# A change to a kernel

A Trainium2 kernel in Tile for eight cores. Each change is traced through the code before it is run; then its result is given, and at the end why.

## The inputs

From the reference program:

~~~python
kernel_name = 'mk_macaron_d1_jaxref_r8_110c62'
~~~

The reference program's inputs, by name, type and shape, before any split over the cores:

~~~text
L0_attn_hidden_states: bfloat16 [1, 2048, 128]
L0_attn_Wq: bfloat16 [128, 128]
L0_attn_Wk: bfloat16 [128, 128]
L0_attn_Wv: bfloat16 [128, 128]
L0_attn_Wg: bfloat16 [128, 128]
L0_attn_Wo: bfloat16 [128, 128]
L0_attn_sk_w1: bfloat16 [128, 16]
L0_attn_sk_w2: bfloat16 [16, 256]
L0_attn_sk_b2: bfloat16 [256]
L0_attn_sv_w1: bfloat16 [128, 16]
L0_attn_sv_w2: bfloat16 [16, 256]
L0_attn_sv_b2: bfloat16 [256]
L0_attn_gnorm_w: bfloat16 [32]
L0_ffn_shared_gate: bfloat16 [256, 128]
L0_ffn_shared_up: bfloat16 [256, 128]
L0_ffn_shared_down: bfloat16 [128, 256]
L0_ffn_gate_w: bfloat16 [8, 128, 256]
L0_ffn_up_w: bfloat16 [8, 128, 256]
L0_ffn_down_w: bfloat16 [8, 256, 128]
L0_ffn_router_w: bfloat16 [8, 128]
L0_ffn_routing_bias: bfloat16 [8]
~~~

## The kernel

This version passes the check below.

~~~python
import ml_dtypes
import numpy as np
import concourse.bass as bass
from concourse import mybir
F32 = mybir.dt.float32
F32R = mybir.dt.float32r
BF16 = mybir.dt.bfloat16
F16 = mybir.dt.float16
ALU = mybir.AluOpType
ACT = mybir.ActivationFunctionType
AX = mybir.AxisListType
NCORES = 8
T = 256
D = 128
NE = 9
SH = 8
GROUPS = [list(range(8))]
EXP_LO = float(np.exp(-64.0))
KCOS, KSIN, QCOS, QSIN, B4, B2, ONES, TAB_N = 0, 64, 128, 384, 640, 644, 646, 774
BLK, B4T, CTAB_N = 0, 128, 256
def input_shard_spec():
    return {"L0_attn_hidden_states": (None, ("core_a", "core_b", "hbm"), None)}
def _table():
    half = 16
    inv = (1.0 / 10000.0 ** (np.arange(half, dtype=np.float32) / half)).astype(np.float32)
    tab = np.zeros((NCORES, 128, TAB_N), np.float32)
    p = np.arange(128)
    for r in range(NCORES):
        pos = (r * T + np.arange(T)).astype(np.float32)
        ang = (pos[:, None] * inv[None, :]).astype(np.float32)
        c = np.concatenate([np.cos(ang), np.cos(ang)], 1)
        s = np.concatenate([-np.sin(ang), np.sin(ang)], 1)
        for tt in range(2):
            tab[r, :, KCOS + tt * 32:KCOS + tt * 32 + 32] = c[tt * 128:tt * 128 + 128]
            tab[r, :, KSIN + tt * 32:KSIN + tt * 32 + 32] = s[tt * 128:tt * 128 + 128]
        scale = np.float32(32 ** -0.5)
        tab[r, :, QCOS:QCOS + T] = np.tile(c.T, (4, 1)) * scale
        tab[r, :, QSIN:QSIN + T] = np.tile(s.T, (4, 1)) * scale
        tab[r, :, B4:B4 + 4] = (p[:, None] // 32) == np.arange(4)[None, :]
        tab[r, :, B2:B2 + 2] = (p[:, None] // 64) == np.arange(2)[None, :]
        tab[r, :8, ONES:ONES + 128] = (np.arange(8) < r)[:, None]
    return tab
def _const():
    tab = np.zeros((128, CTAB_N), np.float32)
    p = np.arange(128)
    tab[:, BLK:BLK + 128] = ((p[:, None] // 32) == (p[None, :] // 32)) / 32.0
    tab[:4, B4T:B4T + 128] = np.arange(4)[:, None] == (p[None, :] // 32)
    return tab
def _prefix():
    pre = np.zeros((NCORES, 8, 16, 6, 128), np.float32)
    for r in range(NCORES):
        for p in range(16):
            for g in range(2):
                for h in range(4):
                    pre[r, :r, p, g, 32 * h + 16 * g + p] = 1.0
            for g in range(4):
                for j in range(2):
                    pre[r, :r, p, 2 + g, 64 * j + 16 * g + p] = 1.0
    return pre.reshape(NCORES, 128, 768)
def _select():
    sel = np.zeros((16, 8, 128), np.float32)
    for k in range(16):
        sel[k, k % 8] = 0.5
    return sel.astype(ml_dtypes.bfloat16)
def kernel(tc, ins, outs):
    nc = tc.nc
    f = {k[3:]: v for k, v in ins.items()}
    out = outs[0]
    x_d = f["attn_hidden_states"]
    last = {}
    with (
        tc.sbuf_pool(name="const", bufs=1) as cp,
        tc.sbuf_pool(name="work", bufs=2) as wp,
        tc.psum_pool(name="pm", bufs=1) as pm,
        tc.psum_pool(name="pacc", bufs=1) as pacc,
    ):
        def single(shape, dt, name):
            return cp.tile(shape, dt, name=name)
        turn = [0]
        def bank(name, shape=(128, 512), dt=F32, slot=None):
            if slot is None:
                slot, turn[0] = turn[0], (turn[0] + 1) % 7
            return pm.tile(list(shape), dt, name=name, tag=f"mm{slot}")
        def mm(o, l, r, start=True, stop=True, **kw):
            return nc.tensor.matmul(o, lhsT=l, rhs=r, start=start, stop=stop, skip_group_check=True, **kw)
        E = mybir.EngineType
        by_hand = {E.PE, E.DVE, E.Activation, E.Pool}
        startup = tc.manual_schedule(engines=by_hand)
        startup.__enter__()
        warm = single([128, 1], F32, "warm")
        nc.vector.memset(warm[:], 0.0)
        gate_bf = single([128, 4, 256], BF16, "gate_bf")
        gu = "e h i -> h e i"
        nc.scalar.dma_start(gate_bf[:], f["ffn_gate_w"][0:4].rearrange(gu))
        nc.scalar.activation(warm[:], warm[:], ACT.Silu)
        x_bf = single([128, 2, D], BF16, "x_bf")
        nc.sync.dma_start(x_bf[:], x_d[0].rearrange("(a p) d -> p a d", p=128))
        rw_bf = single([8, D], BF16, "rw_bf")
        nc.sync.dma_start(rw_bf[:], f["ffn_router_w"][:, :])
        rb_bf = single([1, 8], BF16, "rb_bf")
        nc.sync.dma_start(rb_bf[:], f["ffn_routing_bias"][:].unsqueeze(0))
        sg_bf = single([128, 2, D], BF16, "sg_bf")
        su_bf = single([128, 2, D], BF16, "su_bf")
        sd_bf = single([128, 256], BF16, "sd_bf")
        nc.sync.dma_start(sg_bf[:], f["ffn_shared_gate"].rearrange("(p c) h -> p c h", c=2))
        nc.sync.dma_start(su_bf[:], f["ffn_shared_up"].rearrange("(p c) h -> p c h", c=2))
        nc.sync.dma_start(sd_bf[:], f["ffn_shared_down"][:, :])
        sel = single([16, 8, 128], BF16, "sel")
        nc.sync.dma_start(sel[:], nc.inline_tensor(_select(), name="seld")[:, :, :])
        gate = single([128, NE, 256], F32R, "gate")
        up = single([128, NE, 256], F32R, "up")
        down = single([128, NE, 2, D], F32R, "down")
        ident = single([128, 128], F32, "ident")
        nhalf = single([128, 2], F32, "nhalf")
        nc.gpsimd.dma_start(gate[:, 4:8], f["ffn_gate_w"][4:8].rearrange(gu))
        nc.gpsimd.memset(ident[:], 0.0)
        nc.gpsimd.affine_select(out=ident[:], in_=ident[:], compare_op=ALU.not_equal, fill=1.0,
                                            base=0, pattern=[[-1, 128]], channel_multiplier=1)
        nc.gpsimd.memset(nhalf[:], -0.5)
        busy_w = single([128, 512], BF16, "busy_w")
        nc.vector.memset(busy_w[:], 0.0)
        def busy(n, slot=None):
            if n == 0:
                return
            ps = bank("busy", slot=slot)
            for _ in range(n):
                mm(ps[:], busy_w[:, 0:128], busy_w[:])
        busy(8)
        ident_bf = single([128, 128], BF16, "ident_bf")
        ident_h = single([128, 128], F16, "ident_h")
        ones = single([128, 128], F32, "ones")
        nc.vector.memset(ones[:], 1.0)
        ones_bf = single([128, 128], BF16, "ones_bf")
        nc.vector.memset(ones_bf[:], 1.0)
        ones_m = single([128, 128], F32R, "ones_m")
        nc.vector.tensor_scalar(ones_m[:], ones[:], 1.0 / 128, None, ALU.mult)
        nones_m = single([128, 128], F32R, "nones_m")
        nc.vector.tensor_scalar(nones_m[:], ones[:], -1.0 / 128, None, ALU.mult)
        xT0 = wp.tile([128, T], F32R, name="xT0", tag="xr")
        x320 = wp.tile([128, T], F32, name="x320", tag="x32")
        mv = single([128, 2, 2], F32, "mv")
        sts = [wp.tile([128, 6], F32, name=f"st{a}", tag="st") for a in range(2)]
        for a in range(2):
            nc.vector.bn_stats(sts[a][:], x_bf[:, a])
        for a in range(2):
            nc.vector.bn_aggr(mv[:, a], sts[a][:])
        rs = single([128, 2], F32, "rs")
        nc.vector.tensor_scalar(rs[:], mv[:, :, 1], 1e-5, None, ALU.add)
        nc.gpsimd.tensor_tensor(rs[:], rs[:], nhalf[:], op=ALU.pow)
        nc.gpsimd.dma_start(up[:, 0:4], f["ffn_up_w"][0:4].rearrange(gu))
        nc.gpsimd.dma_start(up[:, 4:8], f["ffn_up_w"][4:8].rearrange(gu))
        for lo in (0, 4):
            e = slice(lo, lo + 4)
            nc.gpsimd.dma_start(down[:, e], f["ffn_down_w"][e].rearrange("e (p c) h -> p e c h", c=2))
        nc.vector.tensor_copy(ident_bf[:], ident[:])
        nc.vector.tensor_copy(ident_h[:], ident[:])
        rw32 = single([8, D], F32, "rw32")
        nc.vector.tensor_copy(rw32[:], rw_bf[:])
        for e in range(4):
            nc.scalar.copy(gate[:, e], gate_bf[:, e])
        halves = [slice(0, 128), slice(128, 256)]
        rwT = single([128, 8], F32, "rwT")
        prw = bank("prw")
        nc.tensor.transpose(prw[:, 0:8], rw32[:], ident[0:8, 0:8])
        psh = []
        for i, src in enumerate((sg_bf, su_bf)):
            psh.append(bank(f"psh{i}", (128, 2, 128), BF16))
            for c in range(2):
                nc.tensor.transpose(psh[i][:, c], src[:, c], ident_bf[:])
        nc.vector.tensor_copy(rwT[:], prw[:, 0:8])
        nc.scalar.copy(gate[:, SH].rearrange("h (p c) -> h c p", c=2), psh[0][:])
        xn = single([128, 2, D], F32, "xn")
        pts = []
        for a in range(2):
            nc.vector.tensor_scalar(xn[:, a], x_bf[:, a], mv[:, a, 0:1], rs[:, a:a + 1], ALU.subtract, ALU.mult)
            pts.append(bank(f"pt{a}", (128, 128)))
            nc.tensor.transpose(pts[a][:], xn[:, a], ident[:])
        busy(4)
        nc.scalar.copy(x320[:, halves[0]], pts[0][:])
        nc.vector.tensor_copy(x320[:, halves[1]], pts[1][:])
        nc.vector.tensor_copy(xT0[:, halves[0]], pts[0][:])
        nc.scalar.copy(xT0[:, halves[1]], pts[1][:])
        nc.scalar.activation(up[:, SH].rearrange("h (p c) -> h c p", c=2), psh[1][:], ACT.Copy, scale=0.5)
        ps = bank("psd", (128, 2, 128), BF16)
        for c in range(2):
            nc.tensor.transpose(ps[:, c], sd_bf[:].rearrange("h (p c) -> h c p", c=2)[:, c], ident_bf[:])
        nc.scalar.copy(down[:, SH], ps[:])
        px0 = bank("px0", (128, T), BF16)
        for a in range(2):
            nc.tensor.transpose(px0[:, halves[a]], x_bf[:, a], ident_bf[:])
        x0T = single([128, T], BF16, "x0T")
        nc.vector.tensor_copy(x0T[:], px0[:])
        startup.__exit__(None, None, None)
        def ffn(*args):
            with tc.manual_schedule(engines=by_hand):
                return ffn_body(*args)
        def ffn_body(xT, x32, res, tag, fill):
            lg = bank("lg" + tag)
            for a in range(2):
                mm(lg[:, a * 8:a * 8 + 8], ones_bf[0:1, :], rb_bf[:], start=(a == 0), stop=False)
            for a in range(2):
                mm(lg[:, a * 8:a * 8 + 8], x32[:, halves[a]], rwT[:], start=False)
            sgs = {}
            hhs = {}
            xws = {SH: xT}
            acc = pacc.tile([128, T], F32, name="acc" + tag, tag="acc")
            gs = {}
            def gates(e, act=True):
                g = gs[e] = bank(f"g{tag}{e}")
                for c in range(2):
                    mm(g[:, c * 256:c * 256 + 256], gate[:, e].rearrange("h (p c) -> h c p", c=2)[:, c], xT[:], start=(c == 0))
                if act:
                    silu(e)
            def silu(e):
                sgs[e] = wp.tile([128, 512], F32, name=f"sg{tag}{e}", tag="sg", bufs=NE)
                last["act"] = nc.scalar.activation(sgs[e][:], gs[e][:], ACT.Silu).ins
            def ups(e, split=False):
                u = bank(f"u{tag}{e}")
                for c in range(2):
                    mm(u[:, c * 256:c * 256 + 256], up[:, e].rearrange("h (p c) -> h c p", c=2)[:, c], xws[e][:], start=(c == 0))
                hhs[e] = wp.tile([128, 2, T], F32R, name=f"h{tag}{e}", tag="h", bufs=4)
                if split:
                    for c in range(2):
                        nc.vector.tensor_tensor(hhs[e][:, c], sgs[e][:, c * 256:c * 256 + 256], u[:, c * 256:c * 256 + 256], op=ALU.mult)
                else:
                    nc.vector.tensor_tensor(hhs[e][:].rearrange("p c t -> p (c t)"), sgs[e][:], u[:], op=ALU.mult)
            def downs(e, last_e=False):
                for c in range(2):
                    mm(acc[:], down[:, e, c], hhs[e][:, c], start=False, stop=(last_e and c == 1))
            p = wp.tile([128, 2, 8], F32, name="p" + tag, tag="rp")
            top = wp.tile([128, 2, 8], F32, name="top" + tag, tag="rtop")
            wm = wp.tile([128, 2, 8], F32, name="wm" + tag, tag="rwm")
            sm = wp.tile([128, 2], F32, name="sm" + tag, tag="rsm")
            w = wp.tile([128, 2, 8], F32, name="w" + tag, tag="rw")
            w16 = wp.tile([128, 2, 16], BF16, name="w16" + tag, tag="rw16")
            wT = wp.tile([16, T], BF16, name="wT" + tag, tag="wT")
            nc.scalar.activation(p[:], lg[:, 0:16], ACT.Tanh, scale=0.5)
            gates(SH)
            for a in range(2):
                nc.vector.max(top[:, a], lg[:, a * 8:a * 8 + 8])
            nc.vector.tensor_scalar(p[:], p[:], 1.0, 1e-30, ALU.add, ALU.max)
            for a in range(2):
                nc.vector.scalar_tensor_tensor(wm[:, a], lg[:, a * 8:a * 8 + 8], top[:, a, 1:2], p[:, a], ALU.is_ge, ALU.mult,
                                               accum_out=sm[:, a:a + 1])
            nc.vector.reciprocal(sm[:], sm[:])
            rc = sm[:].unsqueeze(2).to_broadcast([128, 2, 8])
            nc.vector.tensor_tensor(w16[:, :, 0:8], wm[:], rc, op=ALU.mult)
            nc.vector.tensor_tensor(w[:], wm[:], rc, op=ALU.mult)
            nc.vector.tensor_tensor(w16[:, :, 8:16], w[:], w16[:, :, 0:8], op=ALU.subtract)
            gates(0)
            ups(SH)
            for e in range(1, 4):
                gates(e)
            for i, (l, r) in enumerate(res):
                mm(acc[:], l[:], r[:], start=(i == 0), stop=False)
            busy(fill)
            pwT = bank("pwT" + tag, (16, T), BF16)
            for a in range(2):
                nc.tensor.transpose(pwT[:, halves[a]], w16[:, a], ident_bf[:])
            nc.vector.tensor_copy(wT[:], pwT[:])
            gates(4, act=False)
            gates(5, act=False)
            wbs = {}
            def wb(pair):
                b = bank(f"wb{tag}{pair}", (128, 2, 256))
                for j in range(2):
                    mm(b[:, j], sel[:, 2 * pair + j], wT[:], start=(j == 0))
                if pair >= 1:
                    s = wp.tile([128, 2, 256], F32, name=f"wbs{tag}{pair}", tag="wbs", bufs=3)
                    nc.scalar.copy(s[:], b[:])
                    b = s
                wbs[2 * pair] = b[:, 0]
                wbs[2 * pair + 1] = b[:, 1]
            def xw(e):
                t = wp.tile([128, T], F32R, name=f"xw{tag}{e}", tag="xw", bufs=8)
                if e < 2:
                    nc.vector.tensor_tensor(t[:], xT[:].bitcast(F32), wbs[e], op=ALU.mult)
                else:
                    last["pool"] = nc.gpsimd.tensor_tensor(t[:], xT[:].bitcast(F32), wbs[e], op=ALU.mult).ins
                xws[e] = t
            wb(0)
            wb(1)
            for e in range(4):
                xw(e)
            silu(4)
            wb(2)
            xw(4)
            xw(5)
            silu(5)
            ups(0)
            downs(SH)
            ups(1)
            wb(3)
            xw(6)
            xw(7)
            for e in range(2, 8):
                ups(e, split=(e == 7))
                if e in (3, 4):
                    gates(e + 3)
                downs(e - 2)
            downs(6)
            downs(7, last_e=True)
            return acc
        spid = nc.sync.partition_id()
        wa_bf = single([128, 4, D], BF16, "wa_bf")
        for i, n in enumerate(("Wk", "Wv", "Wq", "Wg")):
            nc.sync.dma_start(wa_bf[:, i], f["attn_" + n][:, :])
        w1_bf = single([128, 2, 16], BF16, "w1_bf")
        nc.sync.dma_start(w1_bf[:, 0], f["attn_sk_w1"][:, :])
        nc.sync.dma_start(w1_bf[:, 1], f["attn_sv_w1"][:, :])
        w2_bf = single([16, 2, 256], BF16, "w2_bf")
        nc.sync.dma_start(w2_bf[:, 0], f["attn_sk_w2"][:, :])
        nc.sync.dma_start(w2_bf[:, 1], f["attn_sv_w2"][:, :])
        b2 = single([2, 2, 256], BF16, "b2")
        nc.vector.memset(b2[:], -32.0)
        nc.sync.dma_start(b2[0:1, 0], f["attn_sk_b2"][:].unsqueeze(0))
        nc.sync.dma_start(b2[0:1, 1], f["attn_sv_b2"][:].unsqueeze(0))
        wo_bf = single([128, D], BF16, "wo_bf")
        nc.sync.dma_start(wo_bf[:], f["attn_Wo"][:, :])
        gn_bf = single([128, 1], BF16, "gn_bf")
        for h in range(4):
            nc.sync.dma_start(gn_bf[32 * h:32 * h + 32, :], f["attn_gnorm_w"][:].unsqueeze(1))
        tab = single([128, TAB_N], F32, "tab")
        nc.sync.dma_start(tab[:], nc.inline_tensor(_table(), name="tabd")[bass.ds(spid, 1)].rearrange("o p c -> p (o c)"))
        pre32 = single([128, 6, 128], F32, "pre32")
        nc.sync.dma_start(pre32[:].rearrange("p g c -> p (g c)"),
                          nc.inline_tensor(_prefix(), name="pred")[bass.ds(spid, 1)].rearrange("o p c -> p (o c)"))
        ctab = single([128, CTAB_N], F32, "ctab")
        nc.sync.dma_start(ctab[:], nc.inline_tensor(_const(), name="ctabd")[:, :])
        w12 = single([128, 2, 256], F32R, "w12")
        wa = single([128, 4, D], F32R, "wa")
        wqs = single([128, D], F32R, "wqs")
        wog = single([128, D], F32R, "wog")
        w1T = single([16, 2, 128], BF16, "w1T")
        acc1 = ffn(xT0, x320, [(ident_bf, x0T)], "f1", 1)
        with tc.issue_after(last["act"]):
            nc.scalar.preload_act_table_set("natural_log_exp_and_others")
        with tc.issue_after(last["pool"]):
            nc.gpsimd.tensor_copy(wa[:], wa_bf[:])
            sw = wa_bf[:, 2].rearrange("p (h s d) -> p h s d", h=4, s=2)
            dw = wqs[:].rearrange("p (h s d) -> p h s d", h=4, s=2)
            for i in range(2):
                nc.gpsimd.tensor_copy(dw[:, :, i], sw[:, :, 1 - i])
            gn = single([128, 1], F32, "gn")
            nc.gpsimd.tensor_copy(gn[:], gn_bf[:])
            nc.gpsimd.tensor_tensor(wog[:], wo_bf[:], gn[:].to_broadcast([128, 128]), op=ALU.mult)
            tri = single([128, 128], F32, "tri")
            nc.gpsimd.memset(tri[:], 1.0)
            nc.gpsimd.affine_select(out=tri[:], in_=tri[:], compare_op=ALU.is_ge, fill=0.0,
                                    base=0, pattern=[[1, 128]], channel_multiplier=-1)
            tri_bf = single([128, 128], BF16, "tri_bf")
            nc.gpsimd.tensor_copy(tri_bf[:], tri[:])
            pre_r = single([128, 6, 128], F32R, "pre_r")
            nc.gpsimd.tensor_copy(pre_r[:], pre32[:])
            mone = single([8, 128], F32R, "mone")
            nc.gpsimd.tensor_copy(mone[:], tab[0:8, ONES:ONES + 128])
            neg = single([128, 2, 128], BF16, "neg")
            nc.gpsimd.memset(neg[:], 0.0)
            nc.gpsimd.affine_select(out=neg[:], in_=neg[:], compare_op=ALU.is_ge, fill=-1e30,
                                    base=0, pattern=[[0, 2], [1, 128]], channel_multiplier=-1)
            ctab_r = single([128, CTAB_N], F32R, "ctab_r")
            nc.gpsimd.tensor_copy(ctab_r[:], ctab[:])
            Hvf = [single([128, 2, 4, 32], F32R, f"Hvf{a}") for a in range(2)]
            eps_row = single([1, T], F32R, "eps_row")
            nc.gpsimd.tensor_scalar(eps_row[:], tab[0:1, 0:T], 0.0, 128e-5, ALU.mult, ALU.add)
            zero = single([128, 256], F32, "zero")
            nc.gpsimd.memset(zero[:], 0.0)
            for a in range(2):
                nc.gpsimd.tensor_copy(Hvf[a][:].rearrange("p c g d -> p (c g d)"), zero[:])
        def layernorm(acc, tag, need32, fills):
            ar = single([128, T], F32R, "ar" + tag)
            nc.scalar.copy(ar[:], acc[:])
            fills[0]()
            mm(acc[:], nones_m[:], ar[:], start=False)
            fills[1]()
            sq = wp.tile([128, T], F32R, name="lsq" + tag, tag="lsq")
            nc.scalar.activation(sq[:], acc[:], ACT.Square)
            pvar = bank("pvar" + tag, (128, T), slot=6)
            mm(pvar[:], ones_m[0:1, :], eps_row[:], stop=False)
            mm(pvar[:], ones_m[:], sq[:], start=False)
            fills[2]()
            rs = wp.tile([128, T], F32, name="rs" + tag, tag="rs")
            nc.scalar.activation(rs[:], pvar[:], ACT.Ln)
            last["act"] = nc.scalar.activation(rs[:], rs[:], ACT.Exp, scale=-0.5).ins
            x32 = None
            if need32:
                x32 = wp.tile([128, T], F32, name="x32" + tag, tag="x32")
                nc.vector.tensor_tensor(x32[:], acc[:], rs[:], op=ALU.mult)
            xr = wp.tile([128, T], F32R, name="xr" + tag, tag="xr")
            nc.vector.tensor_tensor(xr[:], acc[:], rs[:], op=ALU.mult)
            d = single([128, T], F32, "d" + tag)
            nc.vector.tensor_copy(d[:], acc[:])
            return d, xr, x32, ar
        psl = []
        def prep0():
            pw1 = bank("pw1", (16, 2, 128), BF16, slot=2)
            for i in range(2):
                nc.tensor.transpose(pw1[:, i], w1_bf[:, i], ident_bf[:])
            nc.vector.tensor_copy(w1T[:], pw1[:])
            busy(1, 3)
        def prep1():
            pw12 = bank("pw12", (128, 2, 256), slot=4)
            for i in range(2):
                mm(pw12[:, i], w1T[:, i], w2_bf[:, i], start=(i == 0))
            nc.vector.tensor_copy(w12[:], pw12[:])
            busy(1, 3)
        def prep2():
            for i in range(2):
                psl.append(bank(f"psl{i}", (128, 2, 256), slot=i))
                for a in range(2):
                    mm(psl[i][:, a], ones_bf[0:2, :], b2[:, i], start=(a == 0), stop=False)
            busy(3, 3)
        with tc.manual_schedule(engines={E.PE}):
            y1T, xaT, _, ar1 = layernorm(acc1, "1", False, (prep0, prep1, prep2))
        xa = [xaT[:, halves[a]] for a in range(2)]
        wkv = [single([128, 2, 256], BF16, f"wkv{i}") for i in range(2)]
        ex = [single([128, 2, 256], F32, f"ex{i}") for i in range(2)]
        kr = single([128, 2, D], F16, "kr")
        v = single([128, 2, D], F16, "v")
        t1 = single([128, 2, 4, 32], F32, "t1")
        t2 = single([128, 2, 4, 32], F32, "t2")
        tq = single([128, 2, T], F32, "tq")
        qT = single([128, T], F16, "qT")
        qTr = single([128, T], F32R, "qTr")
        kT = single([128, T], F16, "kT")
        gc = single([128, T], F32, "gc")
        sgt = single([128, T], F32, "sgt")
        stk = single([128, 64], F32R, "stk")
        stv = single([128, 64], F32R, "stv")
        zrow = [single([1, 256], F32R, f"zrow{i}") for i in range(2)]
        st0 = single([128, 128], F32, "st0")
        ST = single([128, 4, 2, 128], F16, "ST")
        rz = [single([128, 2, 256], F32, f"rz{i}") for i in range(2)]
        every_k = single([128, 4, 2, 64], F32R, "every_k")
        every_v = single([128, 2, 4, 64], F32R, "every_v")
        zall = [single([8, 256], F32R, f"zall{i}") for i in range(2)]
        b4 = tab[:, B4:B4 + 4].unsqueeze(2).to_broadcast([128, 4, 64])
        b2m = tab[:, B2:B2 + 2].unsqueeze(2).to_broadcast([128, 2, 32])
        Hk = [single([128, 4, 64], F32R, f"Hk{a}") for a in range(2)]
        Hk0 = single([128, 4, 64], F32, "Hk0s")
        Hv0 = single([128, 2, 2, 32], F32, "Hv0s")
        lgt = [single([128, 4, 64], F32, f"lgt{a}") for a in range(2)]
        pp = [single([128, 4, 64], BF16, f"pp{a}") for a in range(2)]
        mx = single([128, 2, 4], F32, "mx")
        sm = single([128, 2, 4], F32, "sm")
        epsm = single([128, 2, 4], F32, "epsm")
        epsT = single([4, T], F32R, "epsT")
        ppT = [single([128, 2, 128], BF16, f"ppT{a}") for a in range(2)]
        ppTr = [single([128, 2, 128], F32R, f"ppTr{a}") for a in range(2)]
        wvT = single([128, 2, T], BF16, "wvT")
        def key_states(dst, tiles):
            for h in range(4):
                for a in tiles:
                    mm(dst[32 * h:32 * h + 32, :], kr[:, a, 32 * h:32 * h + 32], wkv[0][:, a, 64 * h:64 * h + 64],
                       start=(a == 0), stop=(a == tiles[-1]), tile_position=(0, 32 * h))
        def value_states(dst, tiles):
            for h in range(4):
                c, j = divmod(h, 2)
                for a in tiles:
                    mm(dst[64 * j:64 * j + 64, 32 * c:32 + 32 * c], wkv[1][:, a, 64 * h:64 * h + 64], v[:, a, 32 * h:32 * h + 32],
                       start=(a == 0), stop=(a == tiles[-1]), tile_position=(0, 64 * j))
        def z_row(i):
            p = bank(f"pzr{i}", (1, 256), slot=6)
            for a in range(2):
                mm(p[:], ones_bf[:, 0:1], wkv[i][:, a], start=(a == 0), stop=(a == 1))
            nc.scalar.copy(zrow[i][:], p[:])
        def z_local(i, slot):
            p = bank(f"pz{i}", (128, 2, 256), slot=slot)
            mm(p[:, 0], tri_bf[:], wkv[i][:, 0], start=True, stop=False)
            mm(p[:, 1], ones_bf[:], wkv[i][:, 0], start=False, stop=False)
            mm(p[:, 1], tri_bf[:], wkv[i][:, 1], start=False, stop=False)
            return p
        def z_inverse(p, i):
            for a in range(2):
                mm(p[:, a], mone[:], zall[i][:], start=False)
            for a in range(2):
                nc.scalar.activation(rz[i][:, a], p[:, a], ACT.Ln)
                nc.scalar.activation(rz[i][:, a], rz[i][:, a], ACT.Exp, scale=-1.0)
        def slots(i):
            nc.scalar.activation(ex[i][:], psl[i][:], ACT.Relu, scale=-1.0)
            nc.scalar.activation(wkv[i][:], ex[i][:], ACT.Exp, scale=-1.0)
        def floor(i):
            nc.vector.tensor_scalar(wkv[i][:], wkv[i][:], EXP_LO, 2.0 ** 46, ALU.max, ALU.mult)
        def attention(cc):
            rk, rz0, rz1, rv = cc.sems
            pat = "R (q p) f -> S (R p) q f"
            for a in range(2):
                mm(psl[0][:, a], xa[a], w12[:, 0], start=False)
            pkv = bank("pkv", (128, 2, 2, D), slot=2)
            for a in range(2):
                mm(pkv[:, a].rearrange("p j d -> p (j d)"), xa[a], wa[:, 0:2].rearrange("p j d -> p (j d)"), start=(a == 0))
            for a in range(2):
                mm(psl[1][:, a], xa[a], w12[:, 1], start=False)
            pq = bank("pq", (128, 2, T), slot=3)
            mm(pq[:, 0], wa[:, 2], xaT[:])
            mm(pq[:, 1], wqs[:], xaT[:], start=False)
            pg = bank("pg", (128, T), slot=4)
            mm(pg[:], wa[:, 3], xaT[:])
            busy(3, 6)
            slots(0)
            kcos = tab[:, KCOS:KCOS + 64].rearrange("p (a d) -> p a d", a=2).unsqueeze(2)
            ksin = tab[:, KSIN:KSIN + 64].rearrange("p (a d) -> p a d", a=2).unsqueeze(2)
            src = pkv[:, :, 0].rearrange("p a (g d) -> p a g d", d=32)
            nc.vector.tensor_tensor(t1[:], src, kcos.to_broadcast([128, 2, 4, 32]), op=ALU.mult)
            nc.vector.tensor_tensor(t2[:, :, :, 0:16], src[:, :, :, 16:32], ksin[:, :, :, 0:16].to_broadcast([128, 2, 4, 16]), op=ALU.mult)
            nc.vector.tensor_tensor(t2[:, :, :, 16:32], src[:, :, :, 0:16], ksin[:, :, :, 16:32].to_broadcast([128, 2, 4, 16]), op=ALU.mult)
            nc.vector.tensor_tensor(kr[:].rearrange("p a d -> p (a d)"), t1[:].rearrange("p a g d -> p (a g d)"),
                                    t2[:].rearrange("p a g d -> p (a g d)"), op=ALU.add)
            floor(0)
            slots(1)
            nc.scalar.copy(v[:], pkv[:, :, 1])
            pstk = bank("pstk", (128, 2, 64), slot=5)
            key_states(pstk[:, 0], (0, 1))
            key_states(pstk[:, 1], (0,))
            nc.vector.tensor_copy(stk[:], pstk[:, 0])
            z_row(0)
            nk = cc.remote_dma_broadcast_einops(every_k[:].rearrange("p h g m -> p (h g) m"), stk[:], remote_sem=rk,
                                                repeat=pat, sizes={"p": 16})
            n0 = cc.remote_dma_broadcast_einops(zall[0][:], zrow[0][:], remote_sem=rz0, repeat="R p f -> S (R p) f")
            pkT = bank("pkT", (128, T), F16, slot=0)
            for a in range(2):
                nc.tensor.transpose(pkT[:, halves[a]], kr[:, a], ident_h[:])
            nc.scalar.copy(kT[:], pkT[:])
            nc.vector.tensor_tensor(tq[:].rearrange("p i t -> p (i t)"), pq[:].rearrange("p i t -> p (i t)"),
                                    tab[:, QCOS:QCOS + 2 * T], op=ALU.mult)
            floor(1)
            nc.vector.tensor_tensor(qT[:], tq[:, 0], tq[:, 1], op=ALU.add)
            nc.scalar.copy(st0[:, 0:64], pstk[:, 1])
            nc.gpsimd.tensor_tensor(Hk0[:], st0[:, 0:64].unsqueeze(1).to_broadcast([128, 4, 64]), b4, op=ALU.mult)
            nc.scalar.copy(gc[:], pg[:])
            pz0 = z_local(0, 1)
            z_row(1)
            n1 = cc.remote_dma_broadcast_einops(zall[1][:], zrow[1][:], remote_sem=rz1, repeat="R p f -> S (R p) f")
            pstv = bank("pstv", (128, 2, 64), slot=3)
            value_states(pstv[:, 0], (0, 1))
            value_states(pstv[:, 1], (0,))
            nc.vector.tensor_copy(stv[:], pstv[:, 0])
            nv = cc.remote_dma_broadcast_einops(every_v[:].rearrange("p j g d -> p (j g) d"), stv[:], remote_sem=rv,
                                                repeat=pat, sizes={"p": 16})
            nc.scalar.copy(st0[:, 64:128], pstv[:, 1])
            for h in range(4):
                hs = slice(32 * h, 32 * h + 32)
                ps = bank(f"S{h}", (128, 2, 128), slot=(2, 4, 5, 0)[h])
                for a in range(2):
                    mm(ps[:, a], kT[hs, halves[a]], qT[hs, halves[a]], start=(a == 0))
                if h < 3:
                    nc.vector.tensor_tensor(ST[:, h], ps[:], tri[:].unsqueeze(1).to_broadcast([128, 2, 128]), op=ALU.mult)
            pwv = bank("pwv", (128, 2, T), BF16, slot=6)
            for c in range(2):
                for a in range(2):
                    nc.tensor.transpose(pwv[:, c, halves[a]], wkv[1][:, a, c * 128:c * 128 + 128], ident_bf[:])
            cc.wait_inc(rz0, n0, acquire=[zall[0][:]])
            cc.wait_inc(rk, nk, acquire=[every_k[:]])
            nc.gpsimd.tensor_tensor(qTr[:], tq[:, 0], tq[:, 1], op=ALU.add)
            z_inverse(pz0, 0)
            pk = bank("pk", (128, 4, 64), slot=3)
            for g in range(2):
                mm(pk[:], pre_r[:, g], every_k[:, :, g], start=(g == 0), stop=(g == 1))
            nc.vector.tensor_tensor(Hk[0][:], pk[:], b4, op=ALU.mult)
            nc.vector.tensor_tensor(ST[:, 3], ps[:], tri[:].unsqueeze(1).to_broadcast([128, 2, 128]), op=ALU.mult)
            nc.gpsimd.tensor_tensor(Hk[1][:], Hk[0][:].bitcast(F32), Hk0[:], op=ALU.add)
            nc.scalar.copy(wvT[:], pwv[:])
            cc.wait_inc(rz1, n1, acquire=[zall[1][:]])
            cc.wait_inc(rv, nv, acquire=[every_v[:]])
            busy(1, 5)
            pn = [bank(f"pn{a}", (128, 256), slot=(2, 4)[a]) for a in range(2)]
            for a in range(2):
                for h in range(4):
                    mm(pn[a][:, h * 64:h * 64 + 64], ST[:, h, a], wkv[0][:, a, h * 64:h * 64 + 64], start=(h == 0), stop=False)
            mm(pn[0][:], qTr[:, halves[0]], Hk[0][:].rearrange("p h m -> p (h m)"), start=False)
            pz1 = z_local(1, 5)
            z_inverse(pz1, 1)
            mm(pn[1][:], qTr[:, halves[1]], Hk[1][:].rearrange("p h m -> p (h m)"), start=False)
            for c in range(2):
                nc.gpsimd.tensor_tensor(Hv0[:, c], st0[:, 64 + 32 * c:96 + 32 * c].unsqueeze(1).to_broadcast([128, 2, 32]), b2m, op=ALU.mult)
            pv = bank("pv", (128, 2, 2, 32), slot=0)
            for g in range(4):
                mm(pv[:].rearrange("p j c d -> p (j c d)"), pre_r[:, 2 + g], every_v[:, :, g], start=(g == 0), stop=(g == 3))
            def scaled(a):
                nc.vector.tensor_tensor(lgt[a][:].rearrange("p h m -> p (h m)"), pn[a][:], rz[0][:, a], op=ALU.mult)
            def row_max(a):
                nc.vector.tensor_reduce(mx[:, a], lgt[a][:], axis=AX.X, op=ALU.max)
            def exps(a):
                nc.vector.tensor_tensor(lgt[a][:], lgt[a][:], mx[:, a].unsqueeze(2).to_broadcast([128, 4, 64]), op=ALU.subtract)
                nc.scalar.activation(lgt[a][:], lgt[a][:], ACT.Exp)
            scaled(0)
            row_max(0)
            scaled(1)
            exps(0)
            row_max(1)
            for c in range(2):
                nc.vector.tensor_tensor(Hvf[0][:, c, 2 * c:2 * c + 2], pv[:].rearrange("p j c d -> p c j d")[:, c], b2m, op=ALU.mult)
                nc.gpsimd.tensor_tensor(Hvf[1][:, c, 2 * c:2 * c + 2], Hvf[0][:, c, 2 * c:2 * c + 2].bitcast(F32), Hv0[:, c], op=ALU.add)
            exps(1)
            nc.gpsimd.tensor_scalar(sgt[:], gc[:], -80.0, None, ALU.max)
            nc.scalar.activation(sgt[:], sgt[:], ACT.Exp, scale=-1.0)
            nc.scalar.activation(sgt[:], sgt[:], ACT.Ln, bias=1.0)
            nc.scalar.activation(sgt[:], sgt[:], ACT.Exp, scale=-1.0)
            ppt = []
            for a in range(2):
                nc.vector.tensor_tensor(pp[a][:].rearrange("p h m -> p (h m)"), lgt[a][:].rearrange("p h m -> p (h m)"), rz[1][:, a], op=ALU.mult)
                ppt.append(bank(f"ppt{a}", (128, 2, 128), BF16, slot=(3, 1)[a]))
                for c in range(2):
                    nc.tensor.transpose(ppt[a][:, c], pp[a][:, 2 * c:2 * c + 2].rearrange("p h m -> p (h m)"), ident_bf[:])
                if a == 0:
                    nc.vector.tensor_reduce(sm[:, 0], lgt[0][:], axis=AX.X, op=ALU.add)
            for a in range(2):
                nc.vector.tensor_copy(ppT[a][:], ppt[a][:])
                nc.gpsimd.tensor_copy(ppTr[a][:], ppT[a][:])
                if a == 0:
                    nc.vector.tensor_reduce(sm[:, 1], lgt[1][:], axis=AX.X, op=ALU.add)
            nc.gpsimd.tensor_tensor(sgt[:], sgt[:], gc[:], op=ALU.mult)
            nc.vector.scalar_tensor_tensor(epsm[:], sm[:], 1e-5, sm[:], ALU.mult, ALU.mult)
            ps, AT, po = {}, {}, {}
            def weights(a):
                for j in range(2):
                    ps[a, j] = bank(f"A{a}{j}", (128, 2, 128), slot=((2, 4), (5, 3))[a][j])
                    AT[a, j] = wp.tile([128, 2, 128], F16, name=f"AT{a}{j}", tag=f"AT{j}")
                mm(ps[a, 1][:], ident_bf[:], neg[:], stop=False)
                for j in (1, 0):
                    for c in range(2):
                        ms = slice(64 * j, 64 * j + 64)
                        mm(ps[a, j][:, c], wvT[ms, c, halves[a]], ppT[a][ms, c], start=(j == 0 and c == 0))
                nc.scalar.activation(AT[a, 1][:], ps[a, 1][:], ACT.Relu)
                nc.vector.tensor_tensor(AT[a, 0][:], ps[a, 0][:], tri[:].unsqueeze(1).to_broadcast([128, 2, 128]), op=ALU.mult)
            def value_pass(a):
                po[a] = bank(f"po{a}", (128, 128), slot=(0, 1)[a])
                for c in range(2):
                    mm(po[a][:], Hvf[a][:, c].rearrange("p g d -> p (g d)"), ppTr[a][:, c], start=(c == 0), stop=False)
                for j in (1, 0):
                    for c in range(2):
                        h = 2 * c + j
                        mm(po[a][32 * h:32 * h + 32, :], v[:, a, 32 * h:32 * h + 32], AT[a, j][:, c], start=False, tile_position=(0, 32 * h))
            weights(0)
            weights(1)
            value_pass(0)
            pe = bank("pe", (4, T), slot=6)
            for a in range(2):
                nc.tensor.transpose(pe[:, halves[a]], epsm[:, a], ident[:])
            pss, og, sq, rr, oT = {}, {}, {}, {}, {}
            def square(a):
                sq[a] = wp.tile([128, 128], F32R, name=f"sq{a}", tag="sq")
                nc.scalar.activation(sq[a][:], po[a][:], ACT.Square)
            def gated(a):
                og[a] = wp.tile([128, 128], F32, name=f"og{a}", tag="og")
                nc.vector.tensor_tensor(og[a][:], po[a][:], sgt[:, halves[a]], op=ALU.mult)
            def mean_square(a):
                pss[a] = bank(f"pss{a}", (128, 128), slot=(2, 4)[a])
                mm(pss[a][:], ctab_r[0:4, B4T:B4T + 128], epsT[:, halves[a]], stop=False)
                mm(pss[a][:], ctab_r[:, BLK:BLK + 128], sq[a][:], start=False)
            def norm(a):
                rr[a] = wp.tile([128, 128], F32, name=f"rr{a}", tag="rr")
                nc.scalar.activation(rr[a][:], pss[a][:], ACT.Ln)
                nc.scalar.activation(rr[a][:], rr[a][:], ACT.Exp, scale=-0.5)
                oT[a] = wp.tile([128, 128], F32R, name=f"oT{a}", tag="oT")
                nc.vector.tensor_tensor(oT[a][:], og[a][:], rr[a][:], op=ALU.mult)
            square(0)
            nc.scalar.copy(epsT[:], pe[:])
            gated(0)
            value_pass(1)
            mean_square(0)
            square(1)
            gated(1)
            norm(0)
            mean_square(1)
            norm(1)
            acc2 = pacc.tile([128, T], F32, name="acc2", tag="acc")
            mm(acc2[:], ident[:], y1T[:], start=True, stop=False)
            for a in range(2):
                mm(acc2[:, halves[a]], wog[:], oT[a][:], start=False, stop=(a == 1))
            return acc2
        with tc.manual_schedule(engines=by_hand):
            with tc.collective(replica_groups=GROUPS, shared_outs=[every_k[:], every_v[:], zall[0][:], zall[1][:]], sems=4) as cc:
                acc2 = attention(cc)
        with tc.manual_schedule(engines={E.PE}):
            x2T, xT2, x322, ar2 = layernorm(acc2, "2", True, (lambda: busy(2, 5), lambda: busy(2, 5), lambda: busy(3, 5)))
        with tc.issue_after(last["act"]):
            nc.scalar.preload_act_table_set("silu_and_others")
        acc3 = ffn(xT2, x322, [(ident, x2T), (ones_m, ar1), (ones_m, ar2)], "f2", 0)
        rT = single([128, T], BF16, "rT")
        nc.vector.tensor_copy(rT[:, halves[0]], acc3[:, halves[0]])
        nc.scalar.copy(rT[:, halves[1]], acc3[:, halves[1]])
        pr = bank("pr", (128, 2, D), BF16)
        for a in range(2):
            nc.tensor.transpose(pr[:, a], rT[:, halves[a]], ident_bf[:])
        res = single([128, 2, D], BF16, "res")
        nc.vector.tensor_copy(res[:], pr[:])
        alls = single([128, 8, 2 * D], BF16, "alls")
        with tc.collective(replica_groups=GROUPS, shared_outs=[alls[:]], sems=1) as cc:
            (recv2,) = cc.sems
            n = cc.remote_dma_broadcast_einops(alls[:], res[:].rearrange("p a d -> p (a d)"), remote_sem=recv2,
                                               repeat="R p f -> S p R f")
            cc.wait_inc(recv2, n, acquire=[alls[:]])
        nc.sync.dma_start(out[0].rearrange("(r a p) d -> p r a d", r=8, p=128),
                          alls[:].rearrange("p r (a d) -> p r a d", a=2))
~~~

## The check

Each version is built for the chip and then run in the instruction-level simulator with its race detector on. The run must end, and the outputs must be finite and agree with the reference within bounds. A version can fail by a data race, a semaphore race, a deadlock, NaN or inf, wrong values, a read of memory that it has not written, or a refusal by the build. The simulator fills memory that was never written with NaN and refuses most reads of bytes that still belong to an earlier tile. Tile gives a tile its slot at its first write; tiles of one tag take their slots in the order in which the code first writes them, while other ready work may be reordered; a deadlock over slots is found when the kernel is built. The race detector takes semaphore waits and drains, with what follows from them, as order. Queue order serves between TensorE's matmuls and transposes, except in the row-tile case below; on another engine it does not order a compute instruction's write after an earlier compute instruction's read, whatever the distance. It also counts as data races, when nothing orders them, two engines on one PSUM bank and 32-partition quadrant, reads included; two matmuls from different row tiles of one tiling mode into one bank and quadrant; and two Pool instructions in which different Q7 cores both read or both write the same 16 partitions, the cores being counted from each operand's start partition. A wait on an engine's compute instruction covers its earlier compute instructions. Most reads of SBUF or PSUM bytes last written under another tensor's name are refused, padding included.

## Change 1, to the kernel above

~~~diff
--- before.py
+++ after.py
@@ -195,7 +195,9 @@
             with tc.manual_schedule(engines=by_hand):
                 return ffn_body(*args)
         def ffn_body(xT, x32, res, tag, fill):
-            lg = bank("lg" + tag)
+            at = {"lg": 2, "g8": 3, "g0": 4, "u8": 5, "g1": 6, "g2": 0, "g3": 1, "busy": 2, "pwT": 3, "g4": 2, "g5": 4, "wb0": 6,
+                  "wb1": 5, "wb2": 0, "u0": 3, "u1": 1, "wb3": 6, "u2": 5, "u3": 2, "g6": 3, "u4": 0, "g7": 4, "u5": 1, "u6": 6, "u7": 5}
+            lg = bank("lg" + tag, slot=at["lg"])
             for a in range(2):
                 mm(lg[:, a * 8:a * 8 + 8], ones_bf[0:1, :], rb_bf[:], start=(a == 0), stop=False)
             for a in range(2):
@@ -206,7 +208,7 @@
             acc = pacc.tile([128, T], F32, name="acc" + tag, tag="acc")
             gs = {}
             def gates(e, act=True):
-                g = gs[e] = bank(f"g{tag}{e}")
+                g = gs[e] = bank(f"g{tag}{e}", slot=at[f"g{e}"])
                 for c in range(2):
                     mm(g[:, c * 256:c * 256 + 256], gate[:, e].rearrange("h (p c) -> h c p", c=2)[:, c], xT[:], start=(c == 0))
                 if act:
@@ -215,7 +217,7 @@
                 sgs[e] = wp.tile([128, 512], F32, name=f"sg{tag}{e}", tag="sg", bufs=NE)
                 last["act"] = nc.scalar.activation(sgs[e][:], gs[e][:], ACT.Silu).ins
             def ups(e, split=False):
-                u = bank(f"u{tag}{e}")
+                u = bank(f"u{tag}{e}", slot=at[f"u{e}"])
                 for c in range(2):
                     mm(u[:, c * 256:c * 256 + 256], up[:, e].rearrange("h (p c) -> h c p", c=2)[:, c], xws[e][:], start=(c == 0))
                 hhs[e] = wp.tile([128, 2, T], F32R, name=f"h{tag}{e}", tag="h", bufs=4)
@@ -253,8 +255,8 @@
                 gates(e)
             for i, (l, r) in enumerate(res):
                 mm(acc[:], l[:], r[:], start=(i == 0), stop=False)
-            busy(fill)
-            pwT = bank("pwT" + tag, (16, T), BF16)
+            busy(fill, at["busy"])
+            pwT = bank("pwT" + tag, (16, T), BF16, slot=at["pwT"])
             for a in range(2):
                 nc.tensor.transpose(pwT[:, halves[a]], w16[:, a], ident_bf[:])
             nc.vector.tensor_copy(wT[:], pwT[:])
@@ -262,7 +264,7 @@
             gates(5, act=False)
             wbs = {}
             def wb(pair):
-                b = bank(f"wb{tag}{pair}", (128, 2, 256))
+                b = bank(f"wb{tag}{pair}", (128, 2, 256), slot=at[f"wb{pair}"])
                 for j in range(2):
                     mm(b[:, j], sel[:, 2 * pair + j], wT[:], start=(j == 0))
                 if pair >= 1:
@@ -361,6 +363,8 @@
             ctab_r = single([128, CTAB_N], F32R, "ctab_r")
             nc.gpsimd.tensor_copy(ctab_r[:], ctab[:])
             Hvf = [single([128, 2, 4, 32], F32R, f"Hvf{a}") for a in range(2)]
+            floor_g = single([128, T], F32, "floor_g")
+            nc.gpsimd.memset(floor_g[:], -80.0)
             eps_row = single([1, T], F32R, "eps_row")
             nc.gpsimd.tensor_scalar(eps_row[:], tab[0:1, 0:T], 0.0, 128e-5, ALU.mult, ALU.add)
             zero = single([128, 256], F32, "zero")
@@ -470,12 +474,9 @@
             mm(p[:, 1], ones_bf[:], wkv[i][:, 0], start=False, stop=False)
             mm(p[:, 1], tri_bf[:], wkv[i][:, 1], start=False, stop=False)
             return p
-        def z_inverse(p, i):
-            for a in range(2):
-                mm(p[:, a], mone[:], zall[i][:], start=False)
-            for a in range(2):
-                nc.scalar.activation(rz[i][:, a], p[:, a], ACT.Ln)
-                nc.scalar.activation(rz[i][:, a], rz[i][:, a], ACT.Exp, scale=-1.0)
+        def z_inverse(p, i, a):
+            nc.scalar.activation(rz[i][:, a], p[:, a], ACT.Ln)
+            nc.scalar.activation(rz[i][:, a], rz[i][:, a], ACT.Exp, scale=-1.0)
         def slots(i):
             nc.scalar.activation(ex[i][:], psl[i][:], ACT.Relu, scale=-1.0)
             nc.scalar.activation(wkv[i][:], ex[i][:], ACT.Exp, scale=-1.0)
@@ -496,7 +497,7 @@
             mm(pq[:, 1], wqs[:], xaT[:], start=False)
             pg = bank("pg", (128, T), slot=4)
             mm(pg[:], wa[:, 3], xaT[:])
-            busy(3, 6)
+            busy(2, 6)
             slots(0)
             kcos = tab[:, KCOS:KCOS + 64].rearrange("p (a d) -> p a d", a=2).unsqueeze(2)
             ksin = tab[:, KSIN:KSIN + 64].rearrange("p (a d) -> p a d", a=2).unsqueeze(2)
@@ -507,6 +508,8 @@
             nc.vector.tensor_tensor(kr[:].rearrange("p a d -> p (a d)"), t1[:].rearrange("p a g d -> p (a g d)"),
                                     t2[:].rearrange("p a g d -> p (a g d)"), op=ALU.add)
             floor(0)
+            nc.vector.tensor_tensor(tq[:].rearrange("p i t -> p (i t)"), pq[:].rearrange("p i t -> p (i t)"),
+                                    tab[:, QCOS:QCOS + 2 * T], op=ALU.mult)
             slots(1)
             nc.scalar.copy(v[:], pkv[:, :, 1])
             pstk = bank("pstk", (128, 2, 64), slot=5)
@@ -521,14 +524,19 @@
             for a in range(2):
                 nc.tensor.transpose(pkT[:, halves[a]], kr[:, a], ident_h[:])
             nc.scalar.copy(kT[:], pkT[:])
-            nc.vector.tensor_tensor(tq[:].rearrange("p i t -> p (i t)"), pq[:].rearrange("p i t -> p (i t)"),
-                                    tab[:, QCOS:QCOS + 2 * T], op=ALU.mult)
             floor(1)
             nc.vector.tensor_tensor(qT[:], tq[:, 0], tq[:, 1], op=ALU.add)
             nc.scalar.copy(st0[:, 0:64], pstk[:, 1])
             nc.gpsimd.tensor_tensor(Hk0[:], st0[:, 0:64].unsqueeze(1).to_broadcast([128, 4, 64]), b4, op=ALU.mult)
             nc.scalar.copy(gc[:], pg[:])
             pz0 = z_local(0, 1)
+            for h in range(4):
+                hs = slice(32 * h, 32 * h + 32)
+                ps = bank(f"S{h}", (128, 2, 128), slot=(2, 4, 5, 0)[h])
+                for a in range(2):
+                    mm(ps[:, a], kT[hs, halves[a]], qT[hs, halves[a]], start=(a == 0))
+                if h < 3:
+                    nc.vector.tensor_tensor(ST[:, h], ps[:], tri[:].unsqueeze(1).to_broadcast([128, 2, 128]), op=ALU.mult)
             z_row(1)
             n1 = cc.remote_dma_broadcast_einops(zall[1][:], zrow[1][:], remote_sem=rz1, repeat="R p f -> S (R p) f")
             pstv = bank("pstv", (128, 2, 64), slot=3)
@@ -538,44 +546,45 @@
             nv = cc.remote_dma_broadcast_einops(every_v[:].rearrange("p j g d -> p (j g) d"), stv[:], remote_sem=rv,
                                                 repeat=pat, sizes={"p": 16})
             nc.scalar.copy(st0[:, 64:128], pstv[:, 1])
-            for h in range(4):
-                hs = slice(32 * h, 32 * h + 32)
-                ps = bank(f"S{h}", (128, 2, 128), slot=(2, 4, 5, 0)[h])
-                for a in range(2):
-                    mm(ps[:, a], kT[hs, halves[a]], qT[hs, halves[a]], start=(a == 0))
-                if h < 3:
-                    nc.vector.tensor_tensor(ST[:, h], ps[:], tri[:].unsqueeze(1).to_broadcast([128, 2, 128]), op=ALU.mult)
             pwv = bank("pwv", (128, 2, T), BF16, slot=6)
             for c in range(2):
                 for a in range(2):
                     nc.tensor.transpose(pwv[:, c, halves[a]], wkv[1][:, a, c * 128:c * 128 + 128], ident_bf[:])
+            nc.gpsimd.tensor_tensor(sgt[:], gc[:], floor_g[:], op=ALU.max)
+            nc.scalar.activation(sgt[:], sgt[:], ACT.Exp, scale=-1.0)
+            nc.scalar.copy(wvT[:], pwv[:])
             cc.wait_inc(rz0, n0, acquire=[zall[0][:]])
             cc.wait_inc(rk, nk, acquire=[every_k[:]])
             nc.gpsimd.tensor_tensor(qTr[:], tq[:, 0], tq[:, 1], op=ALU.add)
-            z_inverse(pz0, 0)
+            for a in range(2):
+                mm(pz0[:, a], mone[:], zall[0][:], start=False)
+            for a in range(2):
+                z_inverse(pz0, 0, a)
             pk = bank("pk", (128, 4, 64), slot=3)
             for g in range(2):
                 mm(pk[:], pre_r[:, g], every_k[:, :, g], start=(g == 0), stop=(g == 1))
             nc.vector.tensor_tensor(Hk[0][:], pk[:], b4, op=ALU.mult)
             nc.vector.tensor_tensor(ST[:, 3], ps[:], tri[:].unsqueeze(1).to_broadcast([128, 2, 128]), op=ALU.mult)
             nc.gpsimd.tensor_tensor(Hk[1][:], Hk[0][:].bitcast(F32), Hk0[:], op=ALU.add)
-            nc.scalar.copy(wvT[:], pwv[:])
             cc.wait_inc(rz1, n1, acquire=[zall[1][:]])
             cc.wait_inc(rv, nv, acquire=[every_v[:]])
-            busy(1, 5)
             pn = [bank(f"pn{a}", (128, 256), slot=(2, 4)[a]) for a in range(2)]
             for a in range(2):
                 for h in range(4):
                     mm(pn[a][:, h * 64:h * 64 + 64], ST[:, h, a], wkv[0][:, a, h * 64:h * 64 + 64], start=(h == 0), stop=False)
             mm(pn[0][:], qTr[:, halves[0]], Hk[0][:].rearrange("p h m -> p (h m)"), start=False)
+            mm(pn[1][:], qTr[:, halves[1]], Hk[1][:].rearrange("p h m -> p (h m)"), start=False)
             pz1 = z_local(1, 5)
-            z_inverse(pz1, 1)
-            mm(pn[1][:], qTr[:, halves[1]], Hk[1][:].rearrange("p h m -> p (h m)"), start=False)
+            for a in range(2):
+                mm(pz1[:, a], mone[:], zall[1][:], start=False)
             for c in range(2):
                 nc.gpsimd.tensor_tensor(Hv0[:, c], st0[:, 64 + 32 * c:96 + 32 * c].unsqueeze(1).to_broadcast([128, 2, 32]), b2m, op=ALU.mult)
             pv = bank("pv", (128, 2, 2, 32), slot=0)
             for g in range(4):
                 mm(pv[:].rearrange("p j c d -> p (j c d)"), pre_r[:, 2 + g], every_v[:, :, g], start=(g == 0), stop=(g == 3))
+            acc2 = pacc.tile([128, T], F32, name="acc2", tag="acc")
+            mm(acc2[:], ident[:], y1T[:], start=True, stop=False)
+            busy(3, 6)
             def scaled(a):
                 nc.vector.tensor_tensor(lgt[a][:].rearrange("p h m -> p (h m)"), pn[a][:], rz[0][:, a], op=ALU.mult)
             def row_max(a):
@@ -585,15 +594,15 @@
                 nc.scalar.activation(lgt[a][:], lgt[a][:], ACT.Exp)
             scaled(0)
             row_max(0)
+            z_inverse(pz1, 1, 0)
+            exps(0)
             scaled(1)
-            exps(0)
             row_max(1)
+            z_inverse(pz1, 1, 1)
             for c in range(2):
                 nc.vector.tensor_tensor(Hvf[0][:, c, 2 * c:2 * c + 2], pv[:].rearrange("p j c d -> p c j d")[:, c], b2m, op=ALU.mult)
                 nc.gpsimd.tensor_tensor(Hvf[1][:, c, 2 * c:2 * c + 2], Hvf[0][:, c, 2 * c:2 * c + 2].bitcast(F32), Hv0[:, c], op=ALU.add)
             exps(1)
-            nc.gpsimd.tensor_scalar(sgt[:], gc[:], -80.0, None, ALU.max)
-            nc.scalar.activation(sgt[:], sgt[:], ACT.Exp, scale=-1.0)
             nc.scalar.activation(sgt[:], sgt[:], ACT.Ln, bias=1.0)
             nc.scalar.activation(sgt[:], sgt[:], ACT.Exp, scale=-1.0)
             ppt = []
@@ -664,8 +673,6 @@
             norm(0)
             mean_square(1)
             norm(1)
-            acc2 = pacc.tile([128, T], F32, name="acc2", tag="acc")
-            mm(acc2[:], ident[:], y1T[:], start=True, stop=False)
             for a in range(2):
                 mm(acc2[:, halves[a]], wog[:], oT[a][:], start=False, stop=(a == 1))
             return acc2
@@ -673,7 +680,7 @@
             with tc.collective(replica_groups=GROUPS, shared_outs=[every_k[:], every_v[:], zall[0][:], zall[1][:]], sems=4) as cc:
                 acc2 = attention(cc)
         with tc.manual_schedule(engines={E.PE}):
-            x2T, xT2, x322, ar2 = layernorm(acc2, "2", True, (lambda: busy(2, 5), lambda: busy(2, 5), lambda: busy(3, 5)))
+            x2T, xT2, x322, ar2 = layernorm(acc2, "2", True, (lambda: None, lambda: busy(1, 5), lambda: busy(3, 5)))
         with tc.issue_after(last["act"]):
             nc.scalar.preload_act_table_set("silu_and_others")
         acc3 = ffn(xT2, x322, [(ident, x2T), (ones_m, ar1), (ones_m, ar2)], "f2", 0)
~~~

### Trace

1. The hunks, in order.
 - `ffn_body`: a dict `at` fixes the PSUM slot of every `mm{slot}` tile (lg, g*, u*, busy, pwT, wb*). `turn` no longer advances there.
 - Setup: new SBUF tile `floor_g` [128,256] F32 with a Pool memset of -80.
 - `z_inverse(p, i, a)` loses its matmuls and its loop. They move inline.
 - Attention head: `busy(3, 6)` becomes `busy(2, 6)`; the `tq` product (reads `pq`, slot 3) moves up behind `floor(0)`.
 - The S loop (slots 2, 4, 5, 0) moves ahead of `z_row(1)` and `pstv`.
 - The gate's max becomes a Pool `tensor_tensor` with `floor_g`, before the waits, and its Exp moves with it. The `wvT` copy moves up.
 - `busy(1,5)` goes; `pn[1]`'s last matmul precedes `pz1` (slot 5).
 - `acc2`'s first matmul moves up behind `pv`; `busy(3, 6)` is added.
 - `z_inverse(pz1, …)` is split around `exps(0)` and `scaled(1)`.
 - The second layernorm has fewer fillers.

2. Does the f1 slot map close a cycle? PE, DVE, Activation and Pool run in written order, so it is enough that each tile's last accessor stands before the next first write in its slot.
 - Slot 2: `lg` is read by Tanh, `max` and `scalar_tensor_tensor`, all before `busy(fill, at["busy"])`; then g4, read by `silu(4)`, written before `ups(3)` takes slot 2.
 - Slot 3: g8 (`silu` inside `gates(SH)`), pwT (`tensor_copy(wT…)`), u0 (product h0), g6, which comes after `ups(3)`.
 - Slot 4: g0, g5 (`silu(5)` stands before `ups(0)`), g7 at e=4.
 - Slot 5: u8, wb1 (copied to `s`), u2, u7.
 - Slot 6: g1, wb0 (read from PSUM by `xw(0)` and `xw(1)` on DVE), wb3 (copied), u6. `wb(3)` follows the four `xw` calls.
 - Slot 0: g2, wb2 (copied), u4. Slot 1: g3, u1, u5.
 Every reader stands before the successor.

3. Are all keys present? `gates` takes 0 to 8 and the dict has g0 to g8; `ups` takes 0 to 8 and has u0 to u8; `wb` takes 0 to 3. No KeyError.

4. f2 has fill 0, so `busy` returns at `if n == 0`. Slot 2 goes lg to g4 directly, with lg's readers earlier. On entry to f2 the slots hold po0, po1, pss0, A11, pss1, the layernorm busy tile and pvar2, each with its reader already written.

5. `turn` after startup: busy 0, prw 1, psh0 2, psh1 3, pt0 4, pt1 5, busy 6, psd 0, px0 1, so turn is 2. The only later caller without a slot is `pr`, now slot 2. Its predecessor u3 has been read by h3. After f1, prep0 takes 2 (u3), the fillers 3 (g6, read by `silu(6)`), pw12 4 (g7), psl 0 and 1 (u4, u5), pvar 6 (u6): all have been read.

6. Does moving `tq` read something unwritten? `pq` is written on PE before `busy(2, 6)`, and `tab` is loaded earlier. `pq`'s matmuls wait on no later DVE work. That frees slot 3 early for `pstv`.

7. The S loop now runs right after `z_local(0, 1)`. S0 takes slot 2 after `pkv`, whose readers are t1, t2 and the `v` copy, all earlier. S1 takes slot 4 after `pg`; its reader `nc.scalar.copy(gc[:], pg[:])` stands one line above `pz0`. S2 takes slot 5 after `pstk`, read by `stk` and the first `st0` copy, both earlier. S3 takes slot 0 after `pkT`, read by the `kT` copy. `qT` precedes the loop on DVE.
 Does the late `ST[:, 3]` product still see S3? The intervening lines bind `p` inside functions, `pstv` and `pwv`, but never `ps`; it still names S3.

8. Row tiles: the S matmuls use K=32 row tiles, each in its own bank. Slot 5 later takes `pz1`, where `mone` (8 rows, row tile 0) writes. Could that meet S2's row tile 64? `pz1`'s first write waits for S2's release, which follows DVE's `ST[:, 2]` read, and that read follows S2's matmuls. So a semaphore path orders them. `pz0` in slot 1 sees only full-row matmuls and then `mone`.

9. `pz0` stays open across the S loop. Its bank is slot 1, and no other start lands there; the bits cleared and set by `z_local` survive, so `mm(pz0[:, a], mone[:], zall[0][:], start=False)` accumulates. It still follows `cc.wait_inc(rz0, …)`, and the `pz1` matmuls follow `wait_inc(rz1, …)`. Both halves' matmuls are issued before the first Ln, so PE does not return to the bank under ACT.

10. The gate. `floor_g` is memset in full on Pool before the attention block; `gc` is copied before the max. All operands are SBUF and start at partition 0, so each Q7 core keeps its own partitions. The growth is 1 KiB.
 Can the Exp hang ACT? ACT order: gc copy, zrow1 copy, second st0 copy, Exp, wvT copy. The Exp needs Pool's max. Even if sends issue from Pool, they need zrow1 (earlier on ACT) and stv (DVE, from `pstv` on PE, which needs v, wkv1 and slot 3). None needs an ACT instruction after the Exp. Nor does the max wait for the remote arrivals, being written before both waits. No cycle.

11. `wvT` reads `pwv` (slot 6), transposed just above; slot 6 was freed by the zrow1 copy. The new `busy(3, 6)` follows that read; `pe` follows busy on PE and is fully written before its copy.

12. `pn[1]`'s last matmul needs `Hk[1]`, a Pool add of `Hk[0]` and `Hk0`, both issued before; no dependency on `pz1` remains. `pv` in slot 0 waits for the `ST[:, 3]` read, which stands earlier.

13. Early `acc2`: tag `acc` has one buffer, so acc1 must be released. Its last accessors are layernorm's `xr` product and the copy into `d`, which is `y1T`; both are traced before attention and need nothing from it. After `start=True` no other start reaches that bank, so the `wog` matmuls accumulate. By the Trainium skill's PSUM page, a start clears only its own bank's bits, so starts elsewhere are harmless. Banks: 7 plus 1 makes 8.

14. The softmax tail. ACT: Ln/Exp of pz1 half 0, Exp lgt0, Ln/Exp half 1, Exp lgt1. DVE: scaled 0, max 0, subtract 0, scaled 1, max 1, then Hvf, subtract 1. `scaled(1)` needs `rz[0][:, 1]`, complete long before; `pp[a]` needs `rz[1][:, a]`, written above it. `ppt1` (slot 1) follows pz0's last Ln, and A10 (slot 5) follows pz1's.

15. Second layernorm: the fillers use slot 5 after A10, which `AT[1,0]` has read on DVE. `lambda: None` is callable.

16. Values: the max against a tile of -80 equals the old scalar max, and accumulation order in `acc2` is unchanged, as is the order within `pn`. The riskiest access is `acc2`'s early first write into acc1's only slot; `nc.vector.tensor_copy(d[:], acc[:])`, earlier and independent of attention, closes it. No fault was found; the forecast is a pass.

Verdict before the run: it passes the check (chance of passing: 90 in 100).

### Result

The version was refused by the build.

~~~text
AssertionError: tensor_tensor on nc.gpsimd: max with in0 dt.float32, in1 dt.float32 and out dt.float32 has no Pool-engine datapath: with a floating-point out the Pool engine runs only pow, or add, subtract and mult on floating-point inputs (neuron-cc: NCC_IBIR766 "the Pool engine only supports pow/add/subtract/mult for float TensorTensor", or NCC_IXCG966 / NCC_IXCG083 when in0 is a 32- or 64-bit integer); use nc.vector.tensor_tensor
~~~

## Trying a fix

The build refuses a `tensor_tensor` on `nc.gpsimd` whose op is max and whose two inputs and output are float32. Change 1 set this off with `nc.gpsimd.tensor_tensor(sgt[:], gc[:], floor_g[:], op=ALU.max)`: `gc`, `floor_g` and `sgt` are all F32 tiles. The message allows only pow, or add, subtract and mult there. The other Pool `tensor_tensor` lines use pow, mult or add, so this is the only such slip. The repair can supply a Pool form of the max that the build accepts. The kernel before the change passed with `nc.gpsimd.tensor_scalar(sgt[:], gc[:], -80.0, None, ALU.max)`. That form, at the new early place, keeps the work on Pool and adds nothing to the DVE order. `floor_g` and its memset then have no reader and go.

~~~diff
--- before.py
+++ after.py
@@ -364,6 +364,4 @@
             nc.gpsimd.tensor_copy(ctab_r[:], ctab[:])
             Hvf = [single([128, 2, 4, 32], F32R, f"Hvf{a}") for a in range(2)]
-            floor_g = single([128, T], F32, "floor_g")
-            nc.gpsimd.memset(floor_g[:], -80.0)
             eps_row = single([1, T], F32R, "eps_row")
             nc.gpsimd.tensor_scalar(eps_row[:], tab[0:1, 0:T], 0.0, 128e-5, ALU.mult, ALU.add)
@@ -551,5 +549,5 @@
                 for a in range(2):
                     nc.tensor.transpose(pwv[:, c, halves[a]], wkv[1][:, a, c * 128:c * 128 + 128], ident_bf[:])
-            nc.gpsimd.tensor_tensor(sgt[:], gc[:], floor_g[:], op=ALU.max)
+            nc.gpsimd.tensor_scalar(sgt[:], gc[:], -80.0, None, ALU.max)
             nc.scalar.activation(sgt[:], sgt[:], ACT.Exp, scale=-1.0)
             nc.scalar.copy(wvT[:], pwv[:])
~~~

The scalar form was accepted in the passing kernel with the same tiles and constant, so the refusal goes and the values stay. The max still follows the `gc` copy and precedes the Exp on ACT. SBUF use falls by 1 KiB per partition. The remaining risk is a fault that the refusal hid, in the fixed slot map, the earlier S loop or the early first write of `acc2`; their readers all stand before the successors. Chance of passing: 88 in 100.

The patched version passed the check.

The run confirms that the refusal is gone and that nothing it hid fails the check; the patched version was not run on a chip. The patch cures the fault for the check. It gives up only the tensor form of the bound; the early place of the max and its Exp stays. `nc.vector.tensor_tensor`, which the message suggests, would keep `floor_g` but put the max into DVE's written order. Removing `floor_g`, not tested alone, is tidying.

## Why change 1 failed

The deciding rule is the build's own, given in its message: on Pool, a floating-point output limits `tensor_tensor` to a short list of operations, and max is not on it. Before the change an immediate protected the line, because `tensor_scalar` with `ALU.max` is a different instruction and the build accepts it there. Turning the constant into a second tensor changed the instruction, not the value.

On a chip. The build refuses this version, so no program exists and nothing reaches a chip.

The trace in hindsight. Step 10 went wrong. It looked at exactly this instruction and checked that the operands are in SBUF, that they start at partition 0, that `floor_g` is written first and that no engine waits in a circle. It never asked whether Pool's `tensor_tensor` has max at all. Step 16 then took equal arithmetic, the old scalar max against a tile of -80, as enough, and its forecast of a pass was wrong.

The printed code gave a warning. In the kernel before the change, Pool's `tensor_tensor` calls use only `ALU.pow`, `ALU.mult` and `ALU.add`, while the one Pool max was a `tensor_scalar`; the edit made a pairing of operation and instruction seen nowhere in the passing kernel. The exact list of allowed operations comes from the message. The Trainium skill's GPSIMD page speaks in general of elementwise max when it advises VectorE.

Step 7 is right that `ps` still names S3. The slot map, the early `acc2` and the moved S loop, which the trace closed, stand unchanged in the patched version.

To carry over. When a change adds a Pool `tensor_tensor` or alters its operation or dtypes, as where it replaces a `tensor_scalar`, check the operation against what that instruction supports on Pool for the output dtype: by this message, a floating-point out allows only pow, or add, subtract and mult on floating-point inputs. A pairing of engine, instruction and operation that the passing kernel never uses is an open question, even when the arithmetic is identical.
